# A change to a kernel

A Trainium2 kernel in Tile. Each change is traced through the code before it is run; then its result is given, and at the end why.

## The inputs

From the reference program:

~~~python
kernel_name = 'mk_gnn_preln_d1_gnn_r8_0cdbfd'
_drawn_inputs = setup_inputs
def setup_inputs(seed: int=0):
    np.random.seed(seed)
    _w = jnp.asarray
    def _rec_inputs():
        import jax
        import jax.numpy as jnp
        _gk = jax.random.key(seed)
        x = -0.0008691 + 1 * jax.random.normal(jax.random.fold_in(_gk, 1), (6250, 128), jnp.float32)
        _s = jax.random.randint(jax.random.fold_in(_gk, 2), (100000,), 0, 6250, jnp.int32)
        _d = jax.random.randint(jax.random.fold_in(_gk, 3), (100000,), 0, 6250, jnp.int32)
        _loop = jnp.arange(6250, dtype=jnp.int32)
        src = jnp.concatenate([_s, _d, _loop])
        dst = jnp.concatenate([_d, _s, _loop])
        _o = jnp.argsort(dst, stable=True)
        src = src[_o]
        dst = dst[_o]
        return (x, src, dst)
    x, src, dst = _rec_inputs()
    def _L0_gnn_setup():
        import jax, jax.numpy as jnp
        import numpy as np
        N_NODES = 1250
        N_EDGES = 80000
        IN_CH = 128
        OUT_CH = 128
        key = jax.random.key(seed)
        k1, k2, k3, k4 = jax.random.split(key, 4)
        x = jax.random.normal(k1, (N_NODES, IN_CH), dtype=jnp.float32)
        edge_index = jax.random.randint(k2, (2, N_EDGES), 0, N_NODES, dtype=jnp.int64)
        bound = 1.0 / np.sqrt(2 * IN_CH)
        W = jax.random.uniform(k3, (OUT_CH, 2 * IN_CH), dtype=jnp.float32, minval=-bound, maxval=bound)
        b = jax.random.uniform(k4, (OUT_CH,), dtype=jnp.float32, minval=-bound, maxval=bound)
        return {'x': x, 'W': W, 'b': b, 'edge_index': edge_index}
    _L0_gnn_all = _L0_gnn_setup()
    _L0_gnn_in = {k: v for k, v in _L0_gnn_all.items() if k in ('W', 'b')}
    del _L0_gnn_all
    return {'x': x, 'src': src, 'dst': dst, 'L0_gnn_W': _L0_gnn_in['W'], 'L0_gnn_b': _L0_gnn_in['b']}
def setup_inputs(seed=0):
    import zlib
    import numpy as np
    out = dict(_drawn_inputs(seed))
    spreads = {}
    factors = {}
    for name, (base, spread) in spreads.items():
        noise = np.random.default_rng([zlib.crc32(name.encode()), seed]).standard_normal(out[name].shape)
        drawn = base * np.exp(spread * noise) if base else spread * noise
        out[name] = jnp.asarray(drawn.astype(out[name].dtype))
    for name, factor in factors.items():
        out[name] = (out[name] * factor).astype(out[name].dtype)
    return out
~~~

## The kernel

This version passes the check below. Parts that the changes do not touch are left out, as marked.

~~~python
import math
from contextlib import ExitStack
import concourse.bass as bass
import concourse.tile as tile
from concourse import mybir
from concourse.masks import make_identity
F32 = mybir.dt.float32
BF16 = mybir.dt.bfloat16
I32 = mybir.dt.int32
I16 = mybir.dt.int16
F16 = mybir.dt.float16
F32R = mybir.dt.float32r
AF = mybir.ActivationFunctionType
ALU = mybir.AluOpType
PSUM = bass.MemoryType.PSUM
DRAM = bass.MemoryType.DRAM
P = 128
FMAX = float.fromhex("0x1.fffffep+127")
BMAX = float.fromhex("0x1p+125")
BIG = 1.0e38
EPS = 1e-5
MAGIC = 12582912.0
L = 125
# ... lines 24 to 29 stand in the diff
TL = 10
NEAR = 4
def divisor_near(n, target, most):
    return min((d for d in range(1, most + 1) if n % d == 0), key=lambda d: abs(d - target))
def gnn_kernel(tc, x, src, dst, W, b, out):
    nc = tc.nc
    N, C = x.shape
    E = src.shape[0]
    Q = N // L
    assert C == P and Q * L == N and Q <= 50 and P * LD >= N and E >= WIN
    SB = divisor_near(E, max(math.isqrt(E), 1 + E // 400), 2048)
    NB = E // SB
    assert NB <= 512
    W2 = WIN
    NBLK = W2 // P
    assert W2 % P == 0
    NS = REST
    NG = NS // U
    assert NS % U == 0
    lo = [max(0, b * P * N // E - NEAR) for b in range(NBLK)]
    hi = [min(LD - 1, (b + 1) * P * N // E + NEAR) for b in range(NBLK)]
    within_ = [[b for b in range(NBLK) if lo[b] <= d <= hi[b]] for d in range(LD)]
    NBM = max(len(w) for w in within_)
    assert all(w and w == list(range(w[0], w[-1] + 1)) for w in within_)
# ... lines 54 to 59 stand in the diff
    A_ = nc.scalar
    T_ = nc.tensor
    def at(ap, offset, pattern):
        return bass.AP(tensor=ap.tensor, offset=ap.offset + offset, ap=pattern)
    def gather(o, table, idx):
        G_.indirect_dma_start(out=o, out_offset=None, in_=table,
                              in_offset=bass.IndirectOffsetOnAxis(ap=idx, axis=0))
    with ExitStack() as ctx:
        const = ctx.enter_context(tc.tile_pool(name="const", bufs=1))
        dram = ctx.enter_context(tc.tile_pool(name="dram", bufs=1, space=DRAM))
        Bt = dram.tile([N, C], F32, name="Bt")
        At = dram.tile([N, C], F32, name="At")
        SelD = dram.tile([KF, Q, L + 1], F16, name="SelD")
        M = dram.tile([P * NS + 1, C], F32, name="M")
        M_v = M[:P * NS].rearrange("(p k) c -> p k c", k=NS)
        bad = const.tile([1, 1], I32, name="bad")
        ident = const.tile([P, P], F32, name="ident")
        with ExitStack() as body:
            body.enter_context(tc.manual_schedule())
            keep = body.enter_context(tc.tile_pool(name="keep", bufs=1))
            rows = body.enter_context(tc.tile_pool(name="rows", bufs=GB))
            identb = keep.tile([P, P], BF16, name="identb")
            Bp = keep.tile([L + 1, 2, Q, C], F32R, name="Bp")
            Sel = keep.tile([KF, Q, L + 1], F16, name="Sel")
            TQ = keep.tile([P, NBLK, P], BF16, name="TQ")
            TD = keep.tile([P, NBLK, P], BF16, name="TD")
            TV = keep.tile([P, NBLK, P], BF16, name="TV")
            Vf = [keep.tile([KF, TL * LD], F16, name=f"Vf{i}") for i in range(2)]
            vbias = keep.tile([Q, 3], F32, name="vbias")
            sbias = keep.tile([P, Q], F32, name="sbias")
            dd = keep.tile([P, LD, 1], BF16, name="dd")
# ... lines 91 to 97 stand in the diff
            ones = keep.tile([P, P], F32, name="ones")
            nbias = keep.tile([P, LD + 1], F32, name="nbias")
            ends = keep.tile([P, LD + 1], F32, name="ends")
            last_e = keep.tile([P, LD], I32, name="last_e")
            has = keep.tile([P, LD], F32, name="has")
            rowbase = keep.tile([P, 1], F32, name="rowbase")
            R48 = keep.tile([P, LD % U, C], F32, name="R48")
            Gt = [None] * NG
            state = {"gathered": 0, "ran": 0, "prev": None}
            def gather_group():
                i = state["gathered"]
                state["gathered"] = i + 1
                G = rows.tile([P, U, C], F32, name="G")
# ... lines 111 to 117 stand in the diff
                    return
                state["ran"] = k + 1
                i, j = divmod(k, U)
                G = Gt[i]
                if state["prev"] is not None:
                    V.scalar_tensor_tensor(G[:, j], state["prev"], slim[:, k:k + 1], G[:, j],
                                           op0=ALU.min, op1=ALU.max)
                state["prev"] = G[:, j]
                if j == U - 1:
                    nc.sync.dma_start(M_v[:, i * U:i * U + U], G)
            Rt = []
            def extract(d):
                g, j = divmod(d, U)
                if j == 0:
                    Rt.append(rows.tile([P, U, C], F32, name="G") if g < LD // U else R48)
                gather(Rt[g][:, j], M[:, :], last_e[:, d:d + 1])
            tiles = [(l0, min(TL, P - l0)) for l0 in range(0, P, TL)]
            cols = [nl * LD for _, nl in tiles]
            hotx = ExitStack()
            oneh, hots = {}, []
            def onehots(t):
# ... lines 139 to 149 left out
                def ends_():
                    for a, f in ((0, 1.0), (Q, -1.0)):
                        G_.memset(oq[:, a], f)
                def sgn(a):
                    A_.activation(oq[:, a, :, :nl], TQ[:, :, ls], AF.Sign, scale=2.0, bias=sbias[:, a:a + 1])
                def val_of(d):
                    bs_ = slice(within_[d][0], within_[d][-1] + 1)
                    o = od[:, d * NBM * TL:d * NBM * TL + NBLK * TL].rearrange("p (b l) -> p b l", l=TL)
                    V.scalar_tensor_tensor(o[:, bs_, :nl], TD[:, bs_, ls], float(d + 1), TV[:, bs_, ls],
                                           op0=ALU.is_equal, op1=ALU.mult)
                def val_last():
                    def every(ap):
                        return ap.rearrange("p (o b) -> p o b", o=1).to_broadcast([P, LD, NBLK])
                    od_last = oneh["last"] = accp.tile([P, LD, NBLK], BF16, name="od_last")
                    V.tensor_tensor(od_last, every(TD[:, :, P - 1]), dd.to_broadcast([P, LD, NBLK]), ALU.is_equal)
# ... lines 165 to 169 left out
            def products(t, bank):
                if t >= len(tiles):
                    return []
                l0, nl = tiles[t]
                n = cols[t]
                m = n // 2
                st = {}
                f = Vf[t % 2]
                def mat(k, b_, odd):
                    if k == 0 and b_ == 0 and not odd:
                        st["v"] = bank()
                    oq, od = oneh[t]
                    l = 2 * k + odd
                    w = hi[b_] - lo[b_] + 1
                    o = st["v"][64 * odd:64 * odd + Q + 1, k * LD + lo[b_]:k * LD + hi[b_] + 1]
                    r = at(od, lo[b_] * NBM * TL + b_ * TL + l, [list(od.ap[0]), [NBM * TL, w]])
                    if l0 + l == P - 1:
                        o = st["v"][64 * odd:64 * odd + Q + 1, k * LD:(k + 1) * LD]
                        r = oneh["last"][:, :, b_]
                    T_.matmul(o, oq[:, :, b_, l], r, start=k == 0 and b_ == 0, stop=b_ == NBLK - 1,
                              skip_group_check=True)
                def out_():
                    for r in (0, 64):
                        A_.copy(vs[r:r + Q + 1, :m], st["v"][r:r + Q + 1, :m])
                def diff():
                    for j in range(2):
                        T_.matmul(st["v"][:, j * m:j * m + m], Diff[:, j], vs[:, :m], start=True, stop=True)
                def rows_u():
                    A_.activation(f[:Q, :n], st["v"][:Q, :n], AF.Identity, bias=vbias[:, 0:1])
                def rows_t():
                    A_.activation(st["v"][:Q, :n], st["v"][:Q, :n], AF.Square, bias=vbias[:, 1:2])
                    A_.activation(f[64:64 + Q, :n], st["v"][:Q, :n], AF.Identity, scale=0.5, bias=vbias[:, 2:3])
                return [lambda k=k, b_=b_, o=o: mat(k, b_, o) for k in range(nl // 2) for b_ in range(NBLK)
                        for o in (0, 1)], [out_, diff, rows_u, rows_t]
            with ExitStack() as pre:
                pool = pre.enter_context(tc.tile_pool(name="pre", bufs=1))
                cmp_ = ExitStack()
                work = cmp_.enter_context(tc.tile_pool(name="work", bufs=3, side="right"))
                ps_d = pre.enter_context(tc.tile_pool(name="ps_d", bufs=1, space=PSUM))
                ps_t = pre.enter_context(tc.tile_pool(name="ps_t", bufs=1, space=PSUM))
                ps_m = pre.enter_context(tc.tile_pool(name="ps_m", bufs=3, space=PSUM))
                dup = ps_d.tile([P, W2], F32, name="dup")
                lasts_i = pool.tile([1, NB], I32, name="lasts_i")
# ... lines 213 to 215 left out
                Bt_q = Bt.rearrange("(q l) c -> l q c", l=L)
                At_q = At.rearrange("(q l) c -> l q c", l=L)
                xg = {}
                def load_x(g, engines):
                    n = min(U, Q - g * U)
                    if g not in xg:
                        xg[g] = rows.tile([P, U, C], F32, name="G") if n == U else pool.tile([P, n, C], F32, name="xt")
                    for e, (p0, p1) in zip(engines, SPLIT):
                        e.dma_start(xg[g][p0:p1, :n], x_q[p0:p1, g * U:g * U + n])
# ... lines 225 to 232 left out
                G_.iota(thr, pattern=[[1, 1]], base=0, channel_multiplier=LD, allow_small_or_imprecise_dtypes=True)
                G_.memset(ones, 1.0)
                make_identity(nc, ident)
                eps = pool.tile([L, 1], F32, name="eps")
                G_.memset(eps, EPS)
                V.memset(badc, 0.0)
                V.tensor_copy(identb, ident)
# ... lines 240 to 244 left out
                part = pool.tile([KF, 1], F32, name="part")
                on = pool.tile([KF, 2], F32, name="on")
                r64 = pool.tile([KF, L + 1], F32, name="r64")
                cm = pool.tile([KF, L + 1], F16, name="cm")
                G_.iota(rr, pattern=[[1, L + 1]], base=-63, channel_multiplier=0, allow_small_or_imprecise_dtypes=True)
                dg = pool.tile([Q, 2, L + 1], F16, name="dg")
                G_.iota(dg[:, 0], pattern=[[2, L + 1]], base=-127, channel_multiplier=0,
                        allow_small_or_imprecise_dtypes=True)
                G_.memset(dg[:, 1], -2.0)
                G_.iota(part, pattern=[[1, 1]], base=0, channel_multiplier=1, allow_small_or_imprecise_dtypes=True)
                none = pool.tile([1, 3, C], F32, name="none")
                for i, v in enumerate((float.fromhex("-0x1.ffep+127"), 0.0, -FMAX / 2)):
                    G_.memset(none[:, i], v)
                lasts_f = pool.tile([1, NB], F32, name="lasts_f")
# ... lines 259 to 265 stand in the diff
                begin = pool.tile([P, 1], F32, name="begin")
                begin_i = pool.tile([P, 1], I32, name="begin_i")
# ... lines 268 to 274 stand in the diff
                LOb = work.tile([P, W2], BF16, name="LOb", bufs=1)
                HIb = work.tile([P, W2], BF16, name="HIb", bufs=1)
# ... lines 277 to 283 stand in the diff
                nmr = pool.tile([L, Q], F32, name="nmr")
                def moments(g):
                    for q in range(g * U, min(g * U + U, Q)):
                        V.bn_stats(stats[:, q], xg[g][:L, q % U])
                    for q in range(g * U, min(g * U + U, Q)):
                        V.bn_aggr(mv[:, q], stats[:, q])
                def group(g):
                    return slice(g * U, min(g * U + U, Q))
                def scales_a(g):
                    A_.activation(rstd[:, group(g)], mv[:, group(g), 1], AF.Sqrt, bias=eps)
                def scales_b(g):
                    r = rstd[:, group(g)]
                    V.reciprocal(r, r)
                    V.scalar_tensor_tensor(nmr[:, group(g)], mv[:, group(g), 0], -1.0, r, op0=ALU.mult, op1=ALU.mult)
                w12 = pool.tile([P, C], F32, name="w12")
                V.tensor_sub(w12, w_sb[:, :C], w_sb[:, C:])
                for i in range(2):
                    V.tensor_scalar(on[:, i:i + 1], part, float(Q + i), None, op0=ALU.is_equal)
                V.tensor_tensor(rr, rr, rr, ALU.mult)
                V.tensor_scalar(r64, rr, 1.0 / 64, None, op0=ALU.mult)
                V.tensor_scalar_add(r64, r64, MAGIC)
                V.tensor_scalar(r64, r64, -MAGIC, -64.0, op0=ALU.add, op1=ALU.mult)
                V.tensor_tensor(rr, rr, r64, ALU.add)
                V.tensor_scalar(rr, rr, -1.0, 1.0, op0=ALU.mult, op1=ALU.add)
                V.tensor_scalar(rr, rr, on[:, 1:2], None, op0=ALU.mult)
                V.scalar_tensor_tensor(cm, r64, on[:, 0:1], rr, op0=ALU.mult, op1=ALU.add)
                bb = pool.tile([1, 3, C], BF16, name="bb")
                bl = pool.tile([1, C], F32, name="bl")
                b3 = pool.tile([3, 2, C], BF16, name="b3")
                V.tensor_copy(bb[:, 0], b_sb)
                V.tensor_sub(bl, b_sb, bb[:, 0])
                V.tensor_copy(bb[:, 1], bl)
# ... lines 316 to 322 stand in the diff
                V.scalar_tensor_tensor(begin, below, float(SB), within, op0=ALU.mult, op1=ALU.add)
                V.tensor_scalar_min(begin, begin, float(E - WIN))
                V.tensor_copy(begin_i, begin)
                gather(dwin, dst.rearrange("(e o) -> e o", o=1), begin_i[:, 0:1])
                gather(swin, src.rearrange("(e o) -> e o", o=1), begin_i[:, 0:1])
# ... lines 328 to 330 left out
                xg[3] = rows.tile([P, U, C], F32, name="G")
# ... lines 332 to 335 left out
                nc.sync.dma_start(M[P * NS:P * NS + 1, :], none[:, 2])
                pb = ps_m.tile([P, 512], F32, name="pm")
                T_.matmul(pb[:1, :P], begin, ident, start=True, stop=True)
# ... lines 339 to 341 left out
                T_.transpose(p[:, :C], w_sb[:, C:], ident)
                T_.transpose(p[:, C:2 * C], w12, ident)
                scales_b(0)
                moments(1)
                V.tensor_copy(bs[:, :P], pb[:1, :P])
                A_.copy(wT, p[:, :2 * C])
                scales_a(1)
                moments(2)
                scales_a(2)
# ... lines 351 to 357 stand in the diff
                G_.memset(Diff, 0.0)
                G_.memset(vs, 0.0)
                for k, f in ((0, 0.5), (1, -0.5), (64, 0.5), (65, -0.5)):
                    o = Diff[:, k // 64, :Q]
                    G_.affine_select(out=o, in_=o, compare_op=ALU.not_equal, fill=f, base=-k, pattern=[[-1, Q]],
                                     channel_multiplier=1)
                G_.iota(dd[:, :, 0], pattern=[[1, LD]], base=1, channel_multiplier=0, allow_small_or_imprecise_dtypes=True)
                G_.memset(adj, 0.0)
                for j, f in enumerate((100.0, -100.0)):
                    G_.affine_select(out=adj[:, j:j + 1], in_=adj[:, j:j + 1], compare_op=ALU.not_equal, fill=f,
                                     base=1 - P, pattern=[[0, 1]], channel_multiplier=1)
                G_.iota(nbias, pattern=[[-2, LD + 1]], base=-1, channel_multiplier=0,
                        allow_small_or_imprecise_dtypes=True)
                G_.iota(rowbase, pattern=[[1, 1]], base=0, channel_multiplier=NS, allow_small_or_imprecise_dtypes=True)
                for i, v in enumerate((62.0, 61.5, -0.125)):
                    G_.memset(vbias[:, i:i + 1], v)
                G_.dma_start(SelD, Sel)
                for i, k in enumerate((0, 64)):
                    G_.dma_start(at(SelD, k * Q * (L + 1), [[(Q + 1) * (L + 1), Q], [1, L + 1]]), dg[:, i])
                for q in range(2):
                    G_.dma_start(SelD[Q + q:Q + q + 1], cm[Q + q:Q + q + 1].rearrange("p (o m) -> p o m", o=1)
                                      .to_broadcast([1, Q, L + 1]))
                G_.dma_start(Sel, SelD)
                dlf = dwin.bitcast(F32)
                dlc = pool.tile([P, WIN], BF16, name="dlc")
# ... lines 383 to 411 stand in the diff
                    for j in range(g):
                        T_.transpose(pt[:, j], s[:, (b0 + j) * P:(b0 + j + 1) * P], identb)
                    A_.copy(t[:, b0:b0 + g], pt[:, :g])
# ... lines 415 to 436 stand in the diff
                    q = 2 * i + j
                    if j == 0:
                        st["xn", i] = lw.tile([L, 2, C], F32, name="xn")
                        st["pt", i] = pts[:, i % 2]
                    A_.activation(st["xn", i][:, j], xg[q // U][:L, q % U], AF.Identity, scale=rstd[:, q:q + 1],
                                  bias=nmr[:, q:q + 1])
                def turn(i):
                    for j in range(2):
                        T_.transpose(st["pt", i][:, j, :L], st["xn", i][:, j], ident[:L, :L])
# ... lines 446 to 448 left out
                def weigh(i, j):
# ... lines 450 to 452 left out
                    T_.matmul(pm[:L, j], st["hT", i][:, j, :L], wT, start=j == 0, stop=False, skip_group_check=True)
                    if j == 1:
                        T_.matmul(pm[:L, :, C:], onesb[:, :L], b3, start=False, stop=False, skip_group_check=True)
                def keep_all(i):
                    if i % 2 == 0:
                        st["ba", i // 2] = lw.tile([L, 4, 2 * C], F32, name="ba", bufs=2)
# ... lines 459 to 461 left out
                def less(i, e):
                    T_.matmul(st["pm", i][:L, :, :C], negid[:L, :L], Bp[:L, e, 2 * i:2 * i + 2], start=False,
                              stop=True, skip_group_check=True)
                def store(i):
                    if i % 2 or i == NH - 1:
# ... lines 467 to 470 left out
                NH = Q // 2
                made = {"ln": 0}
                def step():
                    i = made["ln"]
                    new, mid_, old = i < NH, 0 <= i - 1 < NH, 0 <= i - 2 < NH
                    made["ln"] = i + 1
                    if mid_:
                        relu(i - 1)
                        weigh(i - 1, 0)
                    if old:
                        piece(i - 2, 0)
                        keep_all(i - 2)
                        less(i - 2, 0)
                    if new:
                        norm(i, 0)
                        norm(i, 1)
                    if mid_:
                        weigh(i - 1, 1)
                    if old:
                        piece(i - 2, 1)
# ... lines 491 to 497 stand in the diff
                V.tensor_scalar(dlc, dlf, 0.0, float(LD + 1), op0=ALU.max, op1=ALU.min)
                V.tensor_scalar(qa, swin, -62.0, 0.008, op0=ALU.add, op1=ALU.mult)
                V.tensor_scalar_add(qa, qa, MAGIC)
                V.tensor_scalar_add(q16, qa, -MAGIC)
                V.memset(KA[:, :64], -1.0)
# ... lines 503 to 580 stand in the diff
                V.tensor_scalar(badc[:1, 4:5], bs[:, P - 1:P], float(E - WIN), None, op0=ALU.is_lt)
                V.tensor_scalar(badc[:1, 6:7], bs[:, 0:1], 0.0, None, op0=ALU.is_gt)
                V.tensor_scalar(badc[:1, 8:9], lasts_f[:, NB - 1:NB], float(N - 1), None, op0=ALU.is_lt)
                for c, t, n, v in ((5, nmr, Q, float.fromhex("0x1p10")), (7, w_sb, 2 * C, float.fromhex("0x1p90")), (9, b_sb, C, float.fromhex("0x1p90"))):
                    o = badc[:t.shape[0], c:c + 1]
                    o2 = badc[:t.shape[0], c + 6:c + 7]
                    V.tensor_scalar(junk[:t.shape[0], :n], t, v, None, op0=ALU.is_le, op1=ALU.add, accum_out=o)
                    V.tensor_scalar(junk[:t.shape[0], :n], t, -v, None, op0=ALU.is_ge, op1=ALU.add, accum_out=o2)
                    for a in (o, o2):
# ... lines 590 to 596 stand in the diff
                two = mid.enter_context(tc.tile_pool(name="two", bufs=2, reuse_waits="tile"))
                ps_z = mid.enter_context(tc.tile_pool(name="ps_z", bufs=3, space=PSUM, reuse_waits="tile"))
                ps_s = mid.enter_context(tc.tile_pool(name="ps_s", bufs=2, space=PSUM, reuse_waits="tile"))
                ps_v = mid.enter_context(tc.tile_pool(name="ps_v", bufs=1, space=PSUM, reuse_waits="tile"))
                pairs = [(t, i) for t in range(len(tiles)) for i in range(0, Q, 2)]
                NP_ = Q // 2
                def z_and_onehot(t, i):
                    n = cols[t]
                    oh = ohp.tile([L + 1, 2, 512], F32R, name="oh")
                    for j in range(2):
                        z = ps_z.tile([L + 1, 512], F32, name="z")
                        T_.matmul(z[:, :n], Sel[:, i + j], Vf[t % 2][:, :n], start=True, stop=True)
                        A_.activation(oh[:, j, :n], z[:, :n], AF.Relu)
                    return oh
                def some(fs, left):
                    for f in fs[:math.ceil(len(fs) / max(left, 1))]:
                        fs.pop(0)()
                def sign(c):
                    dump = two.tile([P, NS], BF16, name="dump", bufs=1)
                    A_.activation(dump, sdl, AF.Sign, scale=2.0, bias=nbias[:, c:c + 1], accum_out=ends[:, c:c + 1])
                def load_xo():
                    d0 = (adds[-1][1] if adds else 0)
                    d1 = min(d0 + XG, LD)
                    xo = fin.tile([P, XG, C], F32, name="xo", bufs=2)
# ... lines 621 to 626 left out
                    adds.append((d0, d1, xo))
                def add_xo(n):
                    d0, d1, xo = adds[n]
                    V.tensor_add(xa[:, d0:d1], xa[:, d0:d1], xo[:, :d1 - d0])
                oh = z_and_onehot(*pairs[0])
# ... lines 632 to 638 stand in the diff
                acc2 = None
                for k, (t, i) in enumerate(pairs):
                    n = cols[t]
                    left = NP_ - i // 2
                    if i == 0:
                        acc2 = two.tile([P, 2, 512], F32, name="acc2")
                        if t == len(tiles) - 1:
                            hotx.close()
                            fin = main.enter_context(tc.tile_pool(name="fin", bufs=3, side="right",
                                                                  reuse_waits="tile"))
                            xa = fin.tile([P, LD, C], F32, name="xa", bufs=1)
# ... lines 650 to 652 left out
                        new_products = products(t + 1, lambda: ps_v.tile([P, 512], F32, name="pv"))
                        mats, rest = new_products or ([], [])
# ... lines 655 to 658 left out
                    if (t or not (soon[0] or soon[1])) and i // 2 % 2 == 0:
                        some(mats, (left - 4) / 2)
                    nxt = z_and_onehot(*pairs[k + 1]) if k + 1 < len(pairs) else None
                    for f in rest[:1 if not mats and rest else 0]:
                        rest.pop(0)()
                    ps = ps_s.tile([P, 2, 512], F32, name="ps")
                    for j in range(2):
                        for e in range(2):
                            T_.matmul(ps[:, j, :n], Bp[:, e, i + j], oh[:, j, :n], start=e == 0, stop=e == 1)
                    if i == 0:
# ... lines 669 to 676 stand in the diff
                        for d in range(LD):
                            extract(d)
                    if xa is not None and i in (16, 32):
                        load_xo()
                    for fs in soon:
                        some(fs, 10 - i // 2)
                    for fs, late in zip(hot_fs, (5, 0)):
                        some(fs, left - late)
                    oh = nxt
                    if i == Q - 2:
                        c0 = tiles[t][0] * LD
                        V.tensor_tensor(acc[:, c0:c0 + n].rearrange("p (k two d) -> p two k d", two=2, d=LD),
                                        *(acc2[:, j, :n].rearrange("p (two k d) -> p two k d", two=2, d=LD)
                                          for j in range(2)), ALU.max)
                    if k % 4 == 0 and 0 <= k // 4 - NP_ // 2 <= LD:
                        sign(k // 4 - NP_ // 2)
                    if k // 4 - NP_ // 2 == LD + 1 and k % 4 == 0:
                        V.tensor_scalar(ends, ends, -0.5, 0.5 * NS, op0=ALU.mult, op1=ALU.add)
                        V.tensor_tensor(has, ends[:, 1:], ends[:, :LD], ALU.is_gt)
                        V.tensor_scalar(ends, ends, -1.0, 0.0, op0=ALU.add, op1=ALU.max)
                        V.tensor_scalar(ends, ends, rowbase, float(-P * NS), op0=ALU.add, op1=ALU.add)
                        V.tensor_tensor(has, has, ends[:, 1:], ALU.mult)
                        V.tensor_scalar_add(last_e, has, float(P * NS))
                assert state["ran"] == NS and len(Rt) == 1 + LD // U
                mid.close()
                ps_f = main.enter_context(tc.tile_pool(name="ps_f", bufs=4, space=PSUM, reuse_waits="tile"))
                p = ps_f.tile([P, 4, P], F32, name="pf")
                T_.matmul(p[:1, 0, :16], ones[:, :1], badc, start=True, stop=True)
                acc_v = acc.rearrange("c (p d) -> c d p", d=LD)
# ... lines 706 to 708 left out
                for d0 in range(0, LD, U):
                    g = min(U, LD - d0)
# ... lines 711 to 713 left out
                    o = fin.tile([P, U, C], F32, name="o", bufs=2)
                    for j0 in range(0, g, 4):
                        j1 = min(j0 + 4, g)
                        pf = ps_f.tile([P, 4, P], F32, name="pf")
                        for j in range(j0, j1):
                            T_.transpose(pf[:, j - j0], acc_v[:, d0 + j], ident)
                        V.tensor_tensor(o[:, j0:j1], Rt[d0 // U][:, j0:j1], pf[:, :j1 - j0], ALU.max)
                    if d0 == 0:
                        bsum = fin.tile([1, 1], F32, name="bsum", bufs=1)
# ... lines 723 to 734 left out
        with tc.If(beyond > 0):
            with tc.tile_pool(name="any", bufs=1) as pool, tc.tile_pool(name="any2", bufs=2) as work, \
                    tc.tile_pool(name="ps_a", bufs=2, space=PSUM) as ps_a:
# ... lines 738 to 787 left out
~~~

## The check

Each version is built for the chip and then run in the instruction-level simulator with its race detector on. The run must end, and the outputs must be finite and agree with the reference within bounds. A version can fail by a data race, a semaphore race, a deadlock, NaN or inf, wrong values, a read of memory that it has not written, or a refusal by the build. The simulator fills memory that was never written with NaN and refuses most reads of bytes that still belong to an earlier tile. Tile gives a tile its slot at its first write; tiles of one tag take their slots in the order in which the code first writes them, while other ready work may be reordered; a deadlock over slots is found when the kernel is built.

## Change 1, to the kernel above

~~~diff
--- before.py
+++ after.py
@@ -24,6 +24,8 @@
 LD = 49
 WIN = 1792
 REST = 512
+HALF = 1024
+REST0 = 192
 SH = 43
 U = 8
 GB = 6
@@ -54,6 +56,7 @@
     assert all(w[0] >= v[0] for v, w in zip(within_, within_[1:]))
     KF = 64 + Q
     LASTD = N - (P - 1) * LD
+    K1 = REST - REST0
     SPLIT = ((0, L // 16 * 16), (L // 16 * 16, L))
     V = nc.vector
     G_ = nc.gpsimd
@@ -91,7 +94,15 @@
             adj = keep.tile([P, 2], F32, name="adj")
             Diff = keep.tile([P, 2, P], F32, name="Diff")
             vs = keep.tile([P, TL // 2 * LD], F32, name="vs")
-            ridx = keep.tile([P, REST], I32, name="ridx")
+            ridx = [keep.tile([P, n], I32, name=f"ridx{i}") for i, n in enumerate((REST0, K1))]
+            kpos = keep.tile([P, HALF], F16, name="kpos")
+            acc = keep.tile([P, P * LD], F32, name="acc")
+            csum = acc[:, :W2 // 2].bitcast(F16)
+            first = acc[:, W2 // 2:W2].bitcast(BF16)
+            junk = acc[:, W2:W2 * 3 // 2].bitcast(BF16)
+            dwin = acc[:, W2 * 3 // 2:W2 * 5 // 2].bitcast(I32)
+            qa = acc[:, W2 * 5 // 2:W2 * 7 // 2]
+            nres = [keep.tile([P, 1], F32, name=f"nres{i}") for i in range(2)]
             sdl = keep.tile([P, NS], F32, name="sdl")
             slim = keep.tile([P, NS], F32, name="slim")
             badc = keep.tile([P, 16], F32, name="badc")
@@ -111,7 +122,8 @@
                 Gt[i] = G
                 for j in range(U):
                     k = i * U + j
-                    gather(G[:, j], Bt[:, :], ridx[:, k:k + 1])
+                    part = int(k >= REST0)
+                    gather(G[:, j], Bt[:, :], ridx[part][:, k - part * REST0:k - part * REST0 + 1])
             def stream_step():
                 k = state["ran"]
                 if k == NS:
@@ -259,7 +271,6 @@
                 V.tensor_copy(lasts_f, lasts_i)
                 p = ps_m.tile([P, 512], F32, name="pm")
                 T_.matmul(p[:, :NB], ones[:1, :], lasts_f, start=True, stop=True)
-                junk = pool.tile([P, WIN], BF16, name="junk")
                 below = pool.tile([P, 1], F32, name="below")
                 below_i = pool.tile([P, 1], I32, name="below_i")
                 within = pool.tile([P, 1], F32, name="within")
@@ -268,7 +279,6 @@
                 V.tensor_scalar(junk[:, :NB], p[:, :NB], thr, None, op0=ALU.is_lt, op1=ALU.add, accum_out=below)
                 V.tensor_scalar_min(below, below, float(NB - 1))
                 V.tensor_copy(below_i, below)
-                dwin = pool.tile([P, WIN], I32, name="dwin")
                 swin = pool.tile([P, WIN], I32, name="swin")
                 blk = swin[:, :SB]
                 gather(blk, dst.rearrange("(b s) -> b s", s=SB), below_i[:, 0:1])
@@ -277,7 +287,6 @@
                 for b in range(NBLK):
                     G_.memset(LOb[:, b * P:(b + 1) * P], float(lo[b] + 1))
                     G_.memset(HIb[:, b * P:(b + 1) * P], float(hi[b] + 1))
-                kk = pool.tile([P, REST], F32, name="kk")
                 stats = pool.tile([L, Q, 6], F32, name="stats")
                 mv = pool.tile([L, Q, 2], F32, name="mv")
                 rstd = pool.tile([L, Q], F32, name="rstd")
@@ -316,7 +325,6 @@
                 V.tensor_sub(bb[:, 2], bl, bb[:, 1])
                 moments(0)
                 scales_a(0)
-                qa = pool.tile([P, W2], F32, name="qa")
                 blk_f = qa[:, :SB]
                 V.tensor_copy(blk_f, blk)
                 V.tensor_scalar(junk[:, :SB], blk_f, thr, None, op0=ALU.is_lt, op1=ALU.add, accum_out=within)
@@ -351,7 +359,7 @@
                 for g in (1, 2):
                     scales_b(g)
                 G_.memset(Sel.rearrange("p q m -> p (q m)").bitcast(F32), 0.0)
-                G_.iota(kk, pattern=[[1, REST]], base=1, channel_multiplier=0, allow_small_or_imprecise_dtypes=True)
+                G_.iota(kpos, pattern=[[1, HALF]], base=1, channel_multiplier=0, allow_small_or_imprecise_dtypes=True)
                 for v in Vf:
                     G_.memset(v, 1.0)
                 G_.iota(sbias, pattern=[[-2, Q]], base=1, channel_multiplier=0, allow_small_or_imprecise_dtypes=True)
@@ -383,29 +391,34 @@
                 q16 = pool.tile([P, W2], BF16, name="q16")
                 KA = work.tile([P, 64 + W2], I16, name="KA", bufs=1)
                 KB = work.tile([P, 64 + W2], I16, name="KB", bufs=1)
-                first = pool.tile([P, W2], BF16, name="first")
                 val = pool.tile([P, W2], BF16, name="val")
-                csum = pool.tile([P, W2], F16, name="csum")
-                nres = pool.tile([P, 1], F32, name="nres")
-                def count(e, s):
-                    for c0 in range(0, W2, 512):
-                        c1 = min(c0 + 512, W2)
-                        T_.matmul(dup[:, c0:c1], identb, e[:, c0:c1], start=s == 1, stop=s == SH + 3)
-                def shift(s):
-                    e = work.tile([P, W2], BF16, name="eq")
-                    i1 = KB[:, 65 - s:65 - s + W2] if s % 2 else KA[:, 64 - s:64 - s + W2]
-                    V.tensor_tensor(e, KA[:, 64:], i1, ALU.is_equal)
-                    count(e, s)
-                def deep():
-                    s = SH + 1
-                    e = work.tile([P, W2], BF16, name="eq")
-                    V.memset(e[:, :s], 0.0)
-                    V.tensor_tensor(e[:, s:], dlc[:, s:], dlc[:, :W2 - s], ALU.is_equal)
-                    count(e, s)
-                def off(j, bound, op, s):
-                    e = work.tile([P, W2], BF16, name="eq")
-                    V.scalar_tensor_tensor(e, dlc, adj[:, j:j + 1], bound, op0=ALU.add, op1=op)
-                    count(e, s)
+                def count(e, s, c0, c1):
+                    a = c0
+                    while a < c1:
+                        b = min(a // 512 * 512 + 512, c1)
+                        T_.matmul(dup[:, a:b], identb, e[:, a - c0:b - c0], start=s == 1, stop=s == SH + 3)
+                        a = b
+                def shift(s, c0, c1):
+                    e = work.tile([P, HALF], BF16, name="eq", bufs=4)
+                    i1 = KB[:, 65 - s + c0:65 - s + c1] if s % 2 else KA[:, 64 - s + c0:64 - s + c1]
+                    V.tensor_tensor(e[:, :c1 - c0], KA[:, 64 + c0:64 + c1], i1, ALU.is_equal)
+                    count(e, s, c0, c1)
+                def deep(s, c0, c1):
+                    e = work.tile([P, HALF], BF16, name="eq", bufs=4)
+                    a = max(c0, s)
+                    if a > c0:
+                        V.memset(e[:, :a - c0], 0.0)
+                    V.tensor_tensor(e[:, a - c0:c1 - c0], dlc[:, a:c1], dlc[:, a - s:c1 - s], ALU.is_equal)
+                    count(e, s, c0, c1)
+                def off(j, bound, op, s, c0, c1):
+                    e = work.tile([P, HALF], BF16, name="eq", bufs=4)
+                    V.scalar_tensor_tensor(e[:, :c1 - c0], dlc[:, c0:c1], adj[:, j:j + 1], bound[:, c0:c1],
+                                           op0=ALU.add, op1=op)
+                    count(e, s, c0, c1)
+                def tests(c0, c1):
+                    return [lambda s=s: shift(s, c0, c1) for s in range(1, SH + 1)] + [
+                        lambda: deep(SH + 1, c0, c1), lambda: off(0, LOb, ALU.is_lt, SH + 2, c0, c1),
+                        lambda: off(1, HIb, ALU.is_gt, SH + 3, c0, c1)]
                 def turned(s, t, b0):
                     g = min(4, NBLK - b0)
                     pt = ps_m.tile([P, 4, P], BF16, name="ptb", tag="pm")
@@ -415,22 +428,24 @@
                 res = junk
                 pk = dwin
                 sh_ = qa.bitcast(I32)
-                def move(i):
-                    n = W2 - (1 << i)
-                    V.tensor_scalar(sh_[:, :n], pk[:, 1 << i:], 1 << (19 + i), None, op0=ALU.bitwise_and)
-                    V.copy_predicated(pk[:, :n], sh_[:, :n], pk[:, 1 << i:])
-                def spread():
-                    V.tensor_scalar(ridx, pk[:, :REST], 8191, None, op0=ALU.bitwise_and)
-                    V.tensor_scalar(nres, csum[:, W2 - 1:W2], -1.0, float(W2), op0=ALU.mult, op1=ALU.add)
-                    V.tensor_scalar(sh_[:, :REST], pk[:, :REST], 13, 63, op0=ALU.logical_shift_right,
-                                    op1=ALU.bitwise_and)
-                    V.tensor_scalar(kk, kk, nres, 63.0, op0=ALU.is_gt, op1=ALU.mult)
-                    V.tensor_tensor(sdl, sh_[:, :REST], kk, ALU.max)
-                    s = slim[:, 1:NS]
-                    V.tensor_tensor(s, sdl[:, 1:NS], sdl[:, :NS - 1], ALU.is_equal)
+                def place(n, take):
+                    V.scalar_tensor_tensor(pk[:, :n], dlc[:, :n], 8192.0, swin[:, :n], op0=ALU.mult, op1=ALU.add)
+                    V.tensor_tensor(sh_[:, :n], csum[:, :n], take[:, :n], ALU.mult)
+                    V.tensor_scalar(sh_[:, :n], sh_[:, :n], 19, None, op0=ALU.logical_shift_left)
+                    V.tensor_tensor(pk[:, :n], pk[:, :n], sh_[:, :n], ALU.bitwise_or)
+                def move(i, n, cap):
+                    last = (n - 1).bit_length() - 1
+                    n = min(n - (1 << i), cap + (2 << last) - (2 << i))
+                    return [lambda: V.tensor_scalar(sh_[:, :n], pk[:, 1 << i:n + (1 << i)], 1 << (19 + i), None,
+                                                    op0=ALU.bitwise_and),
+                            lambda: V.copy_predicated(pk[:, :n], sh_[:, :n], pk[:, 1 << i:n + (1 << i)])]
+                def limits(k0, k1):
+                    s = slim[:, max(k0, 1):k1]
+                    V.tensor_tensor(s, sdl[:, max(k0, 1):k1], sdl[:, max(k0, 1) - 1:k1 - 1], ALU.is_equal)
                     V.tensor_scalar(s, s, -0.5, FMAX, op0=ALU.add, op1=ALU.mult)
                 ln = ExitStack()
                 lw = ln.enter_context(tc.tile_pool(name="lw", bufs=2))
+                lw2 = ln.enter_context(tc.tile_pool(name="lw2", bufs=1))
                 st = {}
                 pts = ps_t.tile([P, 2, 2, P], F32, name="pt")
                 def norm(i, j):
@@ -491,7 +506,7 @@
                         store(i - 2)
                     if new:
                         turn(i)
-                for _ in range(6):
+                for _ in range(7):
                     step()
                 load_x(4, (nc.sync, nc.sync))
                 V.tensor_scalar(dlf, dwin, thr, 1.0, op0=ALU.subtract, op1=ALU.add)
@@ -503,78 +518,112 @@
                 V.memset(KB[:, :64], -1.0)
                 V.scalar_tensor_tensor(KA[:, 64:], dlc, 64.0, q16, op0=ALU.mult, op1=ALU.add)
                 V.tensor_copy(KB[:, 64:], KA[:, 63:63 + W2])
+                f_ = first[:, 1:]
+                V.scalar_tensor_tensor(f_, dlf[:, 1:], 1.0, dlf[:, :WIN - 1], op0=ALU.mult, op1=ALU.is_lt,
+                                       accum_out=badc[:, 0:1])
+                V.scalar_tensor_tensor(f_, dlf[:, 1:], -1.0, dlf[:, :WIN - 1], op0=ALU.add, op1=ALU.is_gt,
+                                       accum_out=badc[:, 2:3])
                 early = [(s, t, b0) for s, t in ((q16, TQ), (dlc, TD)) for b0 in range(0, NBLK, 4)]
-                tests = [lambda s=s: shift(s) for s in range(1, SH + 1)]
-                tests += [deep, lambda: off(0, LOb, ALU.is_lt, SH + 2), lambda: off(1, HIb, ALU.is_gt, SH + 3)]
-                for n, f in enumerate(tests):
+                for n, f in enumerate(tests(0, HALF)):
                     f()
                     if n in (4, 8):
                         load_x(5 + n // 8, (nc.sync, nc.sync))
                     if n % 8 == 5:
                         step()
-                    elif n % 5 == 2 and early:
+                    if n == 28:
+                        moments(3)
+                        scales_a(3)
+                    if n == 32:
+                        scales_b(3)
+                V.tensor_scalar(val, dlc, 1.0, None, op0=ALU.is_ge)
+                V.tensor_scalar(first, dlc, float(LD), None, op0=ALU.is_le)
+                V.tensor_tensor(val, val, first, ALU.mult)
+                def firsts(c0, c1):
+                    V.scalar_tensor_tensor(first[:, c0:c1], dup[:, c0:c1], 0.0, val[:, c0:c1], op0=ALU.is_equal,
+                                           op1=ALU.mult)
+                    V.tensor_tensor(res[:, c0:c1], val[:, c0:c1], first[:, c0:c1], ALU.subtract)
+                firsts(0, HALF)
+                step()
+                kept = work.tile([P, HALF], BF16, name="eq", bufs=4)
+                V.tensor_scalar(kept, res[:, :HALF], -1.0, 1.0, op0=ALU.mult, op1=ALU.add)
+                V.tensor_tensor_scan(csum[:, :HALF], kept, kept, 0.0, op0=ALU.add, op1=ALU.max)
+                step()
+                place(HALF, res)
+                moments(4)
+                scales_a(4)
+                step()
+                for i in range(10):
+                    for f in move(i, HALF, REST0):
+                        f()
+                    if i == 0:
+                        scales_b(4)
+                    if i % 3 < 2:
+                        step()
+                n0 = nres[0]
+                V.tensor_scalar(n0, csum[:, HALF - 1:HALF], -1.0, float(HALF), op0=ALU.mult, op1=ALU.add)
+                item = lw2.tile([P, REST0], F32, name="item")
+                pad = lw2.tile([P, REST0], F32, name="pad")
+                V.tensor_scalar(sh_[:, :REST0], pk[:, :REST0], (1 << 19) - 1, None, op0=ALU.bitwise_and)
+                V.scalar_tensor_tensor(item, kpos[:, :REST0], n0, sh_[:, :REST0], op0=ALU.is_le, op1=ALU.mult)
+                V.tensor_scalar(pad, kpos[:, :REST0], n0, None, op0=ALU.is_gt)
+                V.tensor_tensor_scan(item, pad, item, 0.0, op0=ALU.mult, op1=ALU.add)
+                V.tensor_copy(sh_[:, :REST0], item)
+                V.tensor_scalar(ridx[0], sh_[:, :REST0], 8191, None, op0=ALU.bitwise_and)
+                V.tensor_scalar(sh_[:, :REST0], sh_[:, :REST0], 13, None, op0=ALU.logical_shift_right)
+                V.tensor_copy(sdl[:, :REST0], sh_[:, :REST0])
+                limits(0, REST0)
+                for g in (5, 6):
+                    moments(g)
+                    scales_a(g)
+                for n, f in enumerate(tests(HALF, W2)):
+                    f()
+                    if n == 3:
+                        for g in (5, 6):
+                            scales_b(g)
+                    if n % 6 == 1 and made["ln"] < NH + 2:
+                        step()
+                    elif n % 5 == 3 and early:
                         turned(*early.pop(0))
-                    if n in (16, 32):
-                        moments(3 + n // 32)
-                        scales_a(3 + n // 32)
-                    if n in (18, 34):
-                        scales_b(3 + n // 32)
-                assert not early
+                assert not early and made["ln"] == NH + 2
+                while state["gathered"] < GB - 1:
+                    gather_group()
                 cmp_.close()
                 hots.append(hotx.enter_context(tc.tile_pool(name="hot0", bufs=1, side="right", reuse_waits="tile")))
                 signs, vals = onehots(0)
-                V.tensor_scalar(val, dlc, 1.0, None, op0=ALU.is_ge)
-                V.tensor_scalar(first, dlc, float(LD), None, op0=ALU.is_le)
-                V.tensor_tensor(val, val, first, ALU.mult)
-                V.scalar_tensor_tensor(first, dup, 0.0, val, op0=ALU.is_equal, op1=ALU.mult)
-                V.tensor_tensor(res, val, first, ALU.subtract)
+                firsts(HALF, W2)
                 V.scalar_tensor_tensor(qa, q16, float(-L), swin, op0=ALU.mult, op1=ALU.add)
                 V.scalar_tensor_tensor(val, qa, float(-L), first, op0=ALU.add, op1=ALU.mult)
-                for n in range(2):
-                    for f in signs[n * 12:n * 12 + 12]:
-                        f()
-                    step()
+                for f in signs[:20]:
+                    f()
                 for b0 in range(0, NBLK, 4):
                     turned(val, TV, b0)
-                for g in (5, 6):
-                    moments(g)
-                    scales_a(g)
+                for f in signs[20:]:
+                    f()
+                V.scalar_tensor_tensor(first[:, :HALF], csum[:, :HALF], -1.0, kpos, op0=ALU.mult, op1=ALU.add)
+                V.scalar_tensor_tensor(res[:, :HALF], first[:, :HALF], float(REST0), res[:, :HALF], op0=ALU.is_gt,
+                                       op1=ALU.mult)
                 V.tensor_scalar(first, res, -1.0, 1.0, op0=ALU.mult, op1=ALU.add)
                 V.tensor_tensor_scan(csum, first, first, 0.0, op0=ALU.add, op1=ALU.max)
-                for g in (5, 6):
-                    scales_b(g)
-                f_ = first[:, 1:]
-                V.scalar_tensor_tensor(f_, dlf[:, 1:], 1.0, dlf[:, :WIN - 1], op0=ALU.mult, op1=ALU.is_lt,
-                                       accum_out=badc[:, 0:1])
-                V.scalar_tensor_tensor(f_, dlf[:, 1:], -1.0, dlf[:, :WIN - 1], op0=ALU.add, op1=ALU.is_gt,
-                                       accum_out=badc[:, 2:3])
-                V.scalar_tensor_tensor(pk, dlc, 8192.0, swin, op0=ALU.mult, op1=ALU.add)
-                V.tensor_tensor(sh_, csum, res, ALU.mult)
-                V.tensor_scalar(sh_, sh_, 19, None, op0=ALU.logical_shift_left)
-                V.tensor_tensor(pk, pk, sh_, ALU.bitwise_or)
-                for n in range(2):
-                    for f in signs[24 + n * 13:37 + n * 13]:
-                        f()
-                    step()
+                place(W2, res)
                 for f in vals:
                     f()
                 bank0 = ps_m.tile([P, 512], F32, name="pm")
-                mats, rest = products(0, lambda: bank0)
-                for f in mats:
-                    f()
-                for i in range(11):
-                    move(i)
-                    if made["ln"] < NH + 2:
-                        step()
-                    if 3 <= i < 7:
-                        rest[i - 3]()
-                while made["ln"] < NH + 2:
-                    step()
-                spread()
+                for fs in products(0, lambda: bank0):
+                    for f in fs:
+                        f()
+                def spread():
+                    V.tensor_scalar(ridx[1], pk[:, :K1], 8191, None, op0=ALU.bitwise_and)
+                    V.tensor_scalar(sh_[:, :K1], pk[:, :K1], 13, 63, op0=ALU.logical_shift_right,
+                                    op1=ALU.bitwise_and)
+                def spread2():
+                    s = qa[:, W2 - K1:]
+                    V.tensor_scalar(nres[1], csum[:, W2 - 1:W2], -1.0, float(W2), op0=ALU.mult, op1=ALU.add)
+                    V.tensor_scalar(badc[:, 1:2], nres[1], float(K1), None, op0=ALU.is_gt)
+                    V.tensor_scalar(s, kpos[:, :K1], nres[1], 63.0, op0=ALU.is_gt, op1=ALU.mult)
+                    V.tensor_tensor(sdl[:, REST0:], sh_[:, :K1], s, ALU.max)
+                later = [f for i in range(11) for f in move(i, W2, K1)]
+                later += [spread, spread2, lambda: limits(REST0, NS)]
                 ln.close()
-                while state["gathered"] < 2:
-                    gather_group()
-                V.tensor_scalar(badc[:, 1:2], nres, float(REST), None, op0=ALU.is_gt)
                 V.tensor_tensor(bs[:, P:], bs[:, 1:P], bs[:, :P - 1], ALU.subtract)
                 V.tensor_scalar(junk[:1, :P - 1], bs[:, P:], float(WIN), None, op0=ALU.is_ge, op1=ALU.add,
                                 accum_out=badc[:1, 3:4])
@@ -590,7 +639,6 @@
                         V.tensor_scalar(a, a, -1.0, float(n), op0=ALU.mult, op1=ALU.add)
             with ExitStack() as main:
                 accp = main.enter_context(tc.tile_pool(name="accp", bufs=1, reuse_waits="tile"))
-                acc = accp.tile([P, P * LD], F32, name="acc")
                 hots.append(hotx.enter_context(tc.tile_pool(name="hot1", bufs=1, side="right", reuse_waits="tile")))
                 mid = ExitStack()
                 ohp = mid.enter_context(tc.tile_pool(name="ohp", bufs=3, reuse_waits="tile"))
@@ -632,7 +680,7 @@
                 soon, hot_fs = list(onehots(1)), [[], []]
                 mats, rest = [], []
                 def due(k):
-                    return min(NS, int(2.05 * min(k, NP_) + 1.6 * max(k - NP_, 0)))
+                    return min(NS, 16 + int(2.0 * min(k, NP_) + 1.6 * max(k - NP_, 0)))
                 XG = 13
                 adds = []
                 xa = None
@@ -669,8 +717,11 @@
                         V.tensor_copy(acc2[:, :, :n], ps[:, :, :n])
                     else:
                         V.tensor_tensor(acc2[:, :, :n], acc2[:, :, :n], ps[:, :, :n], ALU.max)
+                    if later:
+                        later.pop(0)()
                     while state["ran"] < due(k + 1):
                         if state["gathered"] < NG and state["ran"] >= (state["gathered"] - GB + 1) * U:
+                            assert state["gathered"] * U + U <= REST0 or not later
                             gather_group()
                         stream_step()
                     if state["ran"] == NS and not Rt:
~~~

### Trace

1. Hunks in order.
 - Constants `HALF = 1024`, `REST0 = 192`, `K1 = 320`.
 - `keep`: `ridx` split into 192 and 320 columns; new `kpos` and `acc`; `csum`, `first`, `junk`, `dwin`, `qa` become views of `acc`; two `nres`.
 - `gather_group` picks `ridx[part]`.
 - Private tiles `junk`, `dwin`, `kk`, `qa`, `first`, `csum`, `nres` are dropped; an iota fills `kpos`.
 - `count`, `shift`, `deep`, `off` take a column range; `eq` becomes [P, 1024] with 4 buffers; `place`, `move`, `limits` replace the older code; pool `lw2` is new.
 - Seven `step()` calls come first instead of six; the main sequence is rewritten as two compactions, with `moments`/`scales` moved.
 - The second compaction becomes `later`, popped once per pair; `acc` leaves `accp`; `due` changes.

2. Views of `acc`. In fp32 columns: `csum` 0:896, `first` 896:1792, `junk` 1792:2688, `dwin` 2688:4480, `qa` 4480:6272. `P * LD` = 6272, so the last view ends exactly at the end and none overlap.

3. Does `acc` receive results while `later` still needs the views? `later` holds 11*2 + 3 = 25 entries. One is popped at each k = 0..24. The first write to `acc` is at `i == Q - 2`, k = 24, to columns 0:490 over `csum`. `spread2`, the last reader of `csum`, is entry 23. The pop line stands before the acc write, and Tile tracks both as accesses of one tile. This closes.

4. Space. The 25088 B of `acc` replace 3584 + 7168 + 7168 + 3584 + 3584 = 25088 B of private tiles in the first phase. `kpos` replaces `kk` at 2048 B. `lw2` adds 1536 B, and `eq` falls from 10752 to 8192 B.
 Late phase:
 - `keep` sums to about 114592 B, const 544, rows 24576, `od_last` 1376, `ohp` 12288, `two` 9216: 162592 B.
 - `fin` (`xa` 25088, `xo` 13312, `o` 8192, `bsum` 32) brings it to 209216 B.
 - The usable space is about 208 KiB, about 212800 B. The left-out lines may add small tiles; the printed ones fit.

5. `count` over halves. For (0, 1024) the pieces are 0:512 and 512:1024; for (1024, 1792) they are 1024:1536 and 1536:1792. Each stays inside one 2 KiB bank. `start=s == 1` clears bits of its own bank only, as the Trainium skill's PSUM page states for a first matmul, so the second half's start leaves banks 0 and 1 alone. `deep` on the second half has `a = c0`, with no memset. This closes.

6. `move` bounds. HALF: `last` = 9; i = 0 gives n = min(1023, 192 + 1024 - 2) = 1023; i = 9 gives min(512, 192) = 192. W2: `last` = 10; i = 10 gives min(768, 320) = 320. Reads end at n + 2^i, at most 1024 and 1792. An item of rank above the cap that misses one move sits too high for every later one, so it cannot land among the kept ranks. This closes.

7. Padding of the first 192. `item` is zero past `n0`, and the scan `pad*state + item` repeats the last item, so node order is preserved and a max is unaffected. Values stay below 2^19, exact in fp32. The later `first[:, :HALF]` = kpos - csum selects ranks above 192 for the second pass; bf16 rounding above 256 cannot cross 192. This closes.

8. Gathers. `due(25)` is 66, so about 14 groups are gathered while `later` is non-empty. These need columns below 112, inside `ridx[0]`; the assert holds. The five early groups come after `made["ln"] == NH + 2`, so all `Bt` stores and `xg` readers precede them.

9. The layer-norm schedule, since `step()` calls and `scales_*` moved against each other. The reader is `norm`: `A_.activation(st["xn", i][:, j], xg[q // U][:L, q % U], AF.Identity, scale=rstd[:, q:q + 1], bias=nmr[:, q:q + 1])` with `q = 2 * i + j`. So step i needs group i // 4. The writers are `scales_a(g)` for `rstd` and `scales_b(g)` for its reciprocal and `nmr`. Is each group scaled before its first step?
 - The seven first steps are i = 0..6, groups 0 and 1. Groups 0..2 are scaled earlier.
 - In `tests(0, HALF)`, 46 tests, `n % 8 == 5` holds at 5, 13, 21, 29, 37, 45: i = 7..12. Step 12 at n = 45 needs group 3, scaled at n = 28 and n = 32. Good.
 - The step after `firsts` is i = 13, after the scan i = 14, after `scales_a(4)` i = 15: all group 3. Good.
 - The move loop has `scales_b(4)` at loop index 0, before the step. `if i % 3 < 2` holds at 0, 1, 3, 4, 6, 7, 9: seven steps, made["ln"] = 16..22.
 - Steps 16..19 are group 4, good. Step 20, at loop index 6, has q = 40 and 41: group 5.

10. Is group 5 written anywhere before loop index 6? The only calls naming it are `for g in (5, 6): moments(g); scales_a(g)` after `limits(0, REST0)`, and `scales_b` at `n == 3` of the second tests. Both come after the whole move loop. `xg[5]` itself is loaded only at n = 4 of the first tests, so no left-out line of the earlier setup could have taken its moments.
 Steps 20, 21 and 22 therefore read `rstd[:, 40:46]` and `nmr[:, 40:46]` before any instruction writes them. Step 23, at n = 1 of the second tests, also precedes `scales_b(5)` at n = 3.

11. Can Tile repair this by reordering? A dependency is drawn from the access history: a read with no earlier write of those bytes has no producer to wait for, and the later `scales_a(5)` becomes a write after that read. The body is also under `tc.manual_schedule()`. So the read comes first on every schedule.

12. What the read finds. `rstd` and `nmr` lie in pool `pre`; their columns 40 and up have no printed initialisation. The bytes are either never written, hence NaN, or another tile's. A NaN scale and bias would spread through `xn`, the transpose, `hT`, and the matmuls into `Bp` and `Bt`. The root event is the unwritten operand at `norm(20, 0)`.

13. The old order had 6 + 6 + 2 = 14 steps, i up to 13, before groups 5 and 6 were scaled. The extra early step and the steps moved into the first compaction have run ahead of the statistics.

14. Weighing. Layout, halves, compaction and padding close. The certain fault is the read of group 5's unwritten scale and bias at step 20, before any output. The forecast is a failure by a read of never-written memory, with NaN as the nearest alternative name for the same event.

Verdict before the run: it reads memory that it has not written, or goes out of bounds (chance of passing: 4 in 100).

### Result

The version read memory that it had not written, or went out of bounds.

~~~text
RuntimeError: Attempt to read data for sbuf tensor nmr_213 (id: 67) accessed memory that's uninitialized
~~~

## Trying a fix

Steps 9 and 10 of the trace found this fault. The tensor `nmr_213` of the message is the `bias=nmr[:, q:q + 1]` operand of `norm`; `step()` number 20, at `i == 6` of the move loop, takes q = 40 of group 5 before `scales_b(5)` has written it.

~~~diff
--- before.py
+++ after.py
@@ -558,4 +558,9 @@
                     if i == 0:
                         scales_b(4)
+                    if i == 2:
+                        moments(5)
+                        scales_a(5)
+                    if i == 5:
+                        scales_b(5)
                     if i % 3 < 2:
                         step()
@@ -573,12 +578,10 @@
                 V.tensor_copy(sdl[:, :REST0], sh_[:, :REST0])
                 limits(0, REST0)
-                for g in (5, 6):
-                    moments(g)
-                    scales_a(g)
+                moments(6)
+                scales_a(6)
                 for n, f in enumerate(tests(HALF, W2)):
                     f()
                     if n == 3:
-                        for g in (5, 6):
-                            scales_b(g)
+                        scales_b(6)
                     if n % 6 == 1 and made["ln"] < NH + 2:
                         step()
~~~

Group 5 is complete at loop index 5, ahead of steps 20 to 23. Group 6 is complete at `n == 3` of the second tests, ahead of step 24 at `n == 7`. `xg[5]` is loaded in the first tests, so its moments wait only for that transfer. No tile or step is added, and the build was already passed. The remaining risk is a fault in the rewritten compaction, or in a left-out line, that the stop in the simulator hid. Chance of passing: 80 in 100.

The patched version passed the check.

The run confirms that the uninitialized read is gone and that the check stopped at no further fault; the patched version was not run on a chip. The patch cures the fault, since `rstd` and `nmr` of group 5 are now written before step 20 reads them. It gives up only the placement of group 5's preparation after the first compaction: that Vector and Scalar work now stands between the moves. Any place before loop index 6 and after the load of `xg[5]` would serve.

## Why change 1 failed

The rule comes from the code: step i of the layer norm reads the scale and bias of group i // 4, and `scales_a` and `scales_b` of that group are the calls that write them. Before the change the distance protected these lines: only 14 steps, which stay within group 3, ran before groups 5 and 6 were scaled. A chip would be harmed (not run): leftover bytes would serve as scale and bias for nodes' features.

The trace in hindsight. The forecast was right, and by the true cause. Steps 9 and 10 decided it, and their count holds. The result settles the doubt in step 12 between never-written bytes and another tile's: they were uninitialized. Step 8's figure of about 14 groups counts one too many: `due(25)` is used at k = 24, where the pop before it has emptied `later`. While `later` is non-empty, `due(24)` = 64 bounds the stream and 13 groups are gathered, so the step's conclusion stands. Step 4 left open whether the unprinted tiles fit; the build of both versions shows that the whole fits. The pass of the patched version bears out the verdict of step 14 that no other part of the change fails the check.

To carry over. When pipeline steps are moved ahead relative to the calls that prepare their per-group operands, number every step and check that the first one of each group follows that group's last preparing call.
